# A change to a kernel

A Trainium2 kernel in Tile for eight cores. Each change is traced through the code before it is run; then its result is given, and at the end why.

## The inputs

From the reference program:

~~~python
kernel_name = 'mk_seq_postln_d1_jaxref_r2_3c4de4'
_drawn_inputs = setup_float32
def setup_float32(seed: int=0):
    np.random.seed(seed)
    _w = jnp.asarray
    def _L0_attn_setup():
        import jax, jax.numpy as jnp
        import numpy as np
        B, S, D_IN, D_H = (8, 1024, 512, 512)
        LR = 0.01
        key = jax.random.key(0)
        ks = jax.random.split(key, 6)
        return {'in_seq': jax.random.normal(ks[0], (B, S, D_IN), jnp.float32), 'theta_K': jax.random.normal(ks[1], (D_H, D_IN), jnp.float32) * 0.02, 'theta_V': jax.random.normal(ks[2], (D_H, D_IN), jnp.float32) * 0.02, 'theta_Q': jax.random.normal(ks[3], (D_H, D_IN), jnp.float32) * 0.02, 'W0': jax.random.normal(ks[4], (D_H, D_H), jnp.float32) * 0.02, 'b0': jnp.zeros((D_H,), jnp.float32)}
    _L0_attn_in = _L0_attn_setup()
    def _L0_ffn_setup():
        import jax, jax.numpy as jnp
        import numpy as np
        E = 8
        K = 2
        key = jax.random.key(0)
        ks = jax.random.split(key, 8)
        B, T, d = (4, 1024, 512)
        h = 4 * d // E
        s = 0.02
        X = jax.random.normal(ks[0], (B, T, d), jnp.float32)
        routing_W = jax.random.normal(ks[1], (E, d), jnp.float32) * s
        expert_bias = jnp.zeros((E,), jnp.float32)
        sW1 = jax.random.normal(ks[2], (d, h), jnp.float32) * s
        sb1 = jnp.zeros((h,), jnp.float32)
        sW2 = jax.random.normal(ks[3], (h, d), jnp.float32) * s
        sb2 = jnp.zeros((d,), jnp.float32)
        rW1 = jax.random.normal(ks[4], (E, d, h), jnp.float32) * s
        rb1 = jnp.zeros((E, h), jnp.float32)
        rW2 = jax.random.normal(ks[5], (E, h, d), jnp.float32) * s
        rb2 = jnp.zeros((E, d), jnp.float32)
        return dict(X=X, routing_W=routing_W, expert_bias=expert_bias, sW1=sW1, sb1=sb1, sW2=sW2, sb2=sb2, rW1=rW1, rb1=rb1, rW2=rW2, rb2=rb2)
    _L0_ffn_in = _L0_ffn_setup()
    _d = {'L0_attn_in_seq': _L0_attn_in['in_seq'], 'L0_attn_theta_K': _L0_attn_in['theta_K'], 'L0_attn_theta_V': _L0_attn_in['theta_V'], 'L0_attn_theta_Q': _L0_attn_in['theta_Q'], 'L0_attn_W0': _L0_attn_in['W0'], 'L0_attn_b0': _L0_attn_in['b0'], 'L0_ffn_routing_W': _L0_ffn_in['routing_W'], 'L0_ffn_expert_bias': _L0_ffn_in['expert_bias'], 'L0_ffn_sW1': _L0_ffn_in['sW1'], 'L0_ffn_sb1': _L0_ffn_in['sb1'], 'L0_ffn_sW2': _L0_ffn_in['sW2'], 'L0_ffn_sb2': _L0_ffn_in['sb2'], 'L0_ffn_rW1': _L0_ffn_in['rW1'], 'L0_ffn_rb1': _L0_ffn_in['rb1'], 'L0_ffn_rW2': _L0_ffn_in['rW2'], 'L0_ffn_rb2': _L0_ffn_in['rb2']}
    _x0 = _d['L0_attn_in_seq']
    _d['L0_attn_in_seq'] = jax.random.normal(jax.random.fold_in(jax.random.key(0), 1), (2, 4096, 512), dtype=_x0.dtype)
    del _x0
    return _d
def setup_float32(seed=0):
    import zlib
    import numpy as np
    out = dict(_drawn_inputs(seed))
    spreads = {'L0_attn_b0': (0.0, 0.1),
     'L0_ffn_expert_bias': (0.0, 0.1),
     'L0_ffn_sb1': (0.0, 0.506),
     'L0_ffn_sb2': (0.0, 0.1),
     'L0_ffn_rb1': (0.0, 0.324),
     'L0_ffn_rb2': (0.0, 0.1)}
    factors = {'L0_attn_theta_K': 3.154, 'L0_attn_theta_V': 3.217}
    for name, (base, spread) in spreads.items():
        noise = np.random.default_rng([zlib.crc32(name.encode()), seed]).standard_normal(out[name].shape)
        drawn = base * np.exp(spread * noise) if base else spread * noise
        out[name] = jnp.asarray(drawn.astype(out[name].dtype))
    for name, factor in factors.items():
        out[name] = (out[name] * factor).astype(out[name].dtype)
    return out
def setup_inputs():
    return {k: jnp.asarray(v).astype(jnp.bfloat16) for k, v in setup_float32(0).items()}
~~~

## The kernel

This version passes the check below.

~~~python
import concourse.bass as bass
import concourse.tile as tile
from concourse import mybir
from concourse.libnrt import PhysicalAddress, get_dma_mask_from_physical, logical_to_physical_core_id
BF = mybir.dt.bfloat16
F32 = mybir.dt.float32
U32 = mybir.dt.uint32
ALU = mybir.AluOpType
ACT = mybir.ActivationFunctionType
P = 128
NB = 8
T = NB * P
D = 512
KC = 4
H = 256
E = 8
BETA = 0.01 * 2.0 / D
EPS = 1e-5
GROUPS = [list(range(8))]
SF = KC * 513 + 8
AF = 2 * KC * P + P
def input_shard_spec():
    seg = ("core_b", "hbm")
    return {
        "L0_attn_in_seq": ("core_a", seg, None),
        "L0_attn_theta_V": (seg, None),
        "L0_attn_W0": (seg, None),
        "L0_attn_b0": (seg,),
    }
NARM = 512
def _target(arm, rank):
    lg = arm.logical - arm.logical % 8 + rank
    ph = logical_to_physical_core_id(lg, arm.node_id_4, trn_type="TRN2")
    return ph, PhysicalAddress.from_phys(ph, node_id=arm.node_id_4)
def _engines(arm, ph):
    return [e for e in range(16) if get_dma_mask_from_physical(arm.pa.phys, ph) >> e & 1]
def _mask(engines):
    return sum(1 << e for e in engines)
def kernel(tc, ins, outs):
    nc = tc.nc
    out = outs[0]
    mm = nc.tensor.matmul
    x_in = ins["L0_attn_in_seq"]
    NPIECE = 4
    BP = NB // NPIECE
    res_out = [nc.dram_tensor("res_all%d" % q, [7, BP, P, D], BF) for q in range(NPIECE)]
    flip = [0]
    def evac(dst, src, scale=None, bias=None):
        flip[0] ^= 1
        if flip[0]:
            if scale is None:
                nc.scalar.copy(dst, src)
            else:
                nc.scalar.activation(dst, src, ACT.Copy, scale=scale, bias=bias or 0.0)
        else:
            if scale is None:
                nc.vector.tensor_copy(dst, src)
            elif bias is None:
                nc.vector.tensor_scalar(dst, src, scale, None, op0=ALU.mult)
            else:
                nc.vector.tensor_scalar(dst, src, scale, bias, op0=ALU.mult, op1=ALU.add)
    import contextlib
    es = contextlib.ExitStack()
    with es:
        const = es.enter_context(tc.tile_pool(name="const", bufs=1))
        ps = es.enter_context(tc.tile_pool(name="ps", bufs=8, space=bass.MemoryType.PSUM))
        def pst(shape=(P, 512), dt=F32):
            return ps.tile(list(shape), dt, name="acc", tag="acc")
        xh = const.tile([P, NB, D + 1], BF, name="xh")
        x2 = const.tile([P, NB, D], BF, name="x2")
        x2T = const.tile([P, KC, T], BF, name="x2T")
        W1 = const.tile([P, 9, KC, H], BF, name="W1")
        W2 = const.tile([P, 9, 2, D], BF, name="W2")
        b1 = const.tile([P, 18], F32, name="b1")
        b2 = const.tile([16, D], BF, name="b2")
        rWT = const.tile([P, KC, E], BF, name="rWT")
        eb = const.tile([1, E], BF, name="eb")
        ident = const.tile([P, P], BF, name="ident")
        ones = const.tile([P, P], BF, name="ones")
        sAll = const.tile([P, 4, SF], BF, name="sAll")
        rcv = const.tile([P, 4, AF], BF, name="rcv")
        cc = es.enter_context(tc.collective(
            replica_groups=GROUPS, sems=2 + NPIECE,
            shared_outs=[sAll[:], rcv[:]] + [r[:, :, :, :] for r in res_out]))
        def to_group(dst_of, src_of, sem):
            for arm in tc.SwitchCoreId([mybir.EngineType.Pool], n=NARM):
                rank = arm.logical % 8
                tr = []
                for c in range(4):
                    ph, pa = _target(arm, rank - rank % 4 + c)
                    en = _engines(arm, ph)[c::4]
                    tr.append(bass.RemoteDMATransfer(
                        dma_engine_mask=_mask(en), srcs=[src_of(c)],
                        dsts=[bass.Dst(dst_of(rank % 4), rid=pa.rid, pnc=pa.pnc, write_sem=sem.sem)]))
                cc.remote_dma_fused(tr)
        wk = es.enter_context(tc.tile_pool(name="wk", bufs=2))
        at = tc.tile_pool(name="attn", bufs=1)
        ap_ = at.__enter__()
        thK = ap_.tile([P, KC, D], BF, name="thK")
        thQ = ap_.tile([P, KC, D], BF, name="thQ")
        thV = ap_.tile([P, D], BF, name="thV")
        W0 = ap_.tile([P, D], BF, name="W0")
        b0 = ap_.tile([1, P], BF, name="b0")
        nhalf = const.tile([P, 1], F32, name="nhalf")
        phalf = const.tile([P, 1, 1], F32, name="phalf")
        nc.gpsimd.memset(nhalf[:], -0.5)
        nc.gpsimd.memset(phalf[:], 0.5)
        xv = x_in[0].rearrange("(n p) d -> p n d", p=P)
        for i in range(NB):
            eng = nc.sync if i % 2 == 0 else nc.scalar
            eng.dma_start(out=xh[:, i, 0:D], in_=xv[:, i, :])
            if i == 1:
                nc.sync.dma_start(out=thK[:], in_=ins["L0_attn_theta_K"][:, :].rearrange("(c p) d -> p c d", p=P))
        nc.scalar.dma_start(out=thQ[:], in_=ins["L0_attn_theta_Q"][:, :].rearrange("(c p) d -> p c d", p=P))
        nc.sync.dma_start(out=thV[:], in_=ins["L0_attn_theta_V"][:, :])
        nc.sync.dma_start(out=W0[:], in_=ins["L0_attn_W0"][:, :])
        nc.sync.dma_start(out=b0[:], in_=ins["L0_attn_b0"][None, :])
        nc.gpsimd.memset(ones[:], 1.0)
        nc.gpsimd.memset(xh[:, :, D:D + 1], 1.0)
        nc.gpsimd.affine_select(out=ident[:], in_=ones[:], pattern=[[-1, P]], compare_op=ALU.is_equal,
                                fill=0.0, base=0, channel_multiplier=1)
        maskS = ap_.tile([P, P], F32, name="maskS")
        maskP = ap_.tile([P, P], F32, name="maskP")
        nc.gpsimd.memset(maskS[:], -BETA)
        nc.gpsimd.memset(maskP[:], BETA)
        nc.gpsimd.affine_select(out=maskS[:], in_=maskS[:], pattern=[[1, P]], compare_op=ALU.is_gt,
                                fill=0.0, base=0, channel_multiplier=-1)
        nc.gpsimd.affine_select(out=maskP[:], in_=maskP[:], pattern=[[1, P]], compare_op=ALU.is_ge,
                                fill=0.0, base=0, channel_multiplier=-1)
        def transpose_to(dst, srcs):
            t = pst((P, len(srcs), P), BF)
            for k, s in enumerate(srcs):
                nc.tensor.transpose(t[:, k, :], s, ident[:])
            evac(dst, t[:])
        xT = ap_.tile([P, KC, T], BF, name="xT")
        thKT = ap_.tile([P, KC, D], BF, name="thKT", tag="thT")
        for i in range(NB):
            transpose_to(xT[:, :, i * P:(i + 1) * P], [xh[:, i, k * P:(k + 1) * P] for k in range(KC)])
            if i == 1:
                for c in range(KC):
                    transpose_to(thKT[:, :, c * P:(c + 1) * P], [thK[:, c, k * P:(k + 1) * P] for k in range(KC)])
        KT = ap_.tile([P, KC, T], BF, name="KT")
        Kh = ap_.tile([P, NB, D + 1], BF, name="Kh", tag="Kh")
        nc.gpsimd.memset(Kh[:, :, D:D + 1], 1.0)
        for n in range(2):
            for m in range(KC):
                a = pst()
                for k in range(KC):
                    mm(a[:], lhsT=thKT[:, k, m * P:(m + 1) * P], rhs=xT[:, k, n * 512:(n + 1) * 512],
                       start=(k == 0), stop=(k == KC - 1))
                evac(KT[:, m, n * 512:(n + 1) * 512], a[:])
        AT = ap_.tile([P, 36 * P], BF, name="AT", tag="AT")
        def tri(t, j, t0, w):
            o = (NB * j - j * (j - 1) // 2) * P + t0 - j * P
            return t[:, o:o + w]
        def tri_scores(dst, lT, rT, scale, mask):
            for j in range(NB):
                t0 = j * P
                a = pst((P, P))
                for k in range(KC):
                    mm(a[:], lhsT=lT[:, k, t0:t0 + P], rhs=rT[:, k, t0:t0 + P], start=(k == 0), stop=(k == KC - 1))
                nc.vector.scalar_tensor_tensor(out=tri(dst, j, t0, P), in0=a[:], scalar=1.0, in1=mask[:],
                                               op0=ALU.add, op1=ALU.mult)
            for j in range(NB):
                t0 = (j + 1) * P
                while t0 < T:
                    w = min(512, T - t0)
                    a = pst((P, w))
                    for k in range(KC):
                        mm(a[:], lhsT=lT[:, k, j * P:(j + 1) * P], rhs=rT[:, k, t0:t0 + w],
                           start=(k == 0), stop=(k == KC - 1))
                    evac(tri(dst, j, t0, w), a[:], scale, scale)
                    t0 += w
        tri_scores(AT, KT, KT, -BETA, maskS)
        inv_p = tc.tile_pool(name="inv", bufs=2)
        inv = inv_p.__enter__()
        TT = None
        NT = inv.tile([P, NB, P], BF, name="NT", tag="NT")
        Nn = inv.tile([P, NB, P], BF, name="Nn", tag="Nn")
        TT = inv.tile([P, NB, P], BF, name="TT", tag="TT")
        for j in range(NB):
            nc.gpsimd.tensor_copy(NT[:, j, :], tri(AT, j, j * P, P))
            nc.vector.tensor_tensor(TT[:, j, :], tri(AT, j, j * P, P), ident[:], op=ALU.add)
        for h in range(2):
            transpose_to(Nn[:, 4 * h:4 * h + 4, :], [tri(AT, j, j * P, P) for j in range(4 * h, 4 * h + 4)])
        for lev in range(6):
            NT2 = inv.tile([P, NB, P], BF, name="NT2", tag="NT")
            Nn2 = inv.tile([P, NB, P], BF, name="Nn2", tag="Nn")
            TT2 = inv.tile([P, NB, P], BF, name="TT2", tag="TT")
            for h in range(2):
                js = range(4 * h, 4 * h + 4)
                a = pst((P, 4, P))
                for q, j in enumerate(js):
                    mm(a[:, q, :], lhsT=NT[:, j, :], rhs=Nn[:, j, :], start=True, stop=True)
                evac(Nn2[:, 4 * h:4 * h + 4, :], a[:])
                if lev < 5:
                    a = pst((P, 4, P))
                    for q, j in enumerate(js):
                        mm(a[:, q, :], lhsT=Nn[:, j, :], rhs=NT[:, j, :], start=True, stop=True)
                    evac(NT2[:, 4 * h:4 * h + 4, :], a[:])
            for h in range(2):
                js = range(4 * h, 4 * h + 4)
                a = pst((P, 4, P))
                for q, j in enumerate(js):
                    mm(a[:, q, :], lhsT=Nn2[:, j, :], rhs=TT[:, j, :], start=True, stop=True)
                nc.vector.tensor_tensor(TT2[:, 4 * h:4 * h + 4, :], a[:], TT[:, 4 * h:4 * h + 4, :], op=ALU.add)
            NT, Nn, TT = NT2, Nn2, TT2
        Zx = ap_.tile([P, NB, D + 1], BF, name="Zx")
        halves = [(0, 256), (256, 513)]
        for i in range(NB):
            for (c0, c1) in halves:
                if i == 0:
                    rhs = xh[:, 0, c0:c1]
                else:
                    a = pst((P, c1 - c0))
                    for j in range(i):
                        mm(a[:], lhsT=tri(AT, j, i * P, P), rhs=Zx[:, j, c0:c1], start=(j == 0), stop=(j == i - 1))
                    r = inv.tile([P, 257], BF, name="r", tag="r", bufs=4)
                    nc.vector.tensor_tensor(r[:, 0:c1 - c0], a[:], xh[:, i, c0:c1], op=ALU.add)
                    rhs = r[:, 0:c1 - c0]
                a2 = pst((P, c1 - c0))
                mm(a2[:], lhsT=TT[:, i, :], rhs=rhs, start=True, stop=True)
                nc.scalar.copy(Zx[:, i, c0:c1], a2[:])
        for i in range(NB):
            transpose_to(Kh[:, i, 0:D].rearrange("p (c q) -> p c q", c=KC),
                         [KT[:, k, i * P:(i + 1) * P] for k in range(KC)])
        sS = ap_.tile([P, SF], BF, name="sS")
        nc.gpsimd.memset(sS[:, KC * 513:], 0.0)
        for c in range(KC):
            for (c0, c1) in halves:
                a = pst((P, c1 - c0))
                for i in range(NB):
                    mm(a[:], lhsT=Zx[:, i, c * P:(c + 1) * P], rhs=Kh[:, i, c0:c1], start=(i == 0), stop=(i == NB - 1))
                evac(sS[:, c * 513 + c0:c * 513 + c1], a[:], BETA)
        a = pst((P, 8))
        for c in range(KC):
            for i in range(NB):
                mm(a[:, c:c + 1], lhsT=Kh[:, i, c * P:(c + 1) * P], rhs=Zx[:, i, D:D + 1], start=(i == 0), stop=(i == NB - 1))
        for i in range(NB):
            mm(a[:, 4:5], lhsT=ones[:], rhs=Zx[:, i, D:D + 1], start=(i == 0), stop=(i == NB - 1))
        nc.vector.tensor_scalar(sS[:, KC * 513:KC * 513 + 5], a[:, 0:5], BETA, None, op0=ALU.mult)
        to_group(lambda r: sAll[:, r, :], lambda c: sS[:], cc.sems[0])
        cc.wait_inc(cc.sems[0], 16, acquire=[sAll[:]])
        w0T = ap_.tile([P, KC, P], BF, name="w0T")
        thVT = ap_.tile([P, KC, P], BF, name="thVT")
        transpose_to(w0T[:], [W0[:, k * P:(k + 1) * P] for k in range(KC)])
        transpose_to(thVT[:], [thV[:, k * P:(k + 1) * P] for k in range(KC)])
        Est = ap_.tile([P, KC, P], F32, name="Est")
        Wst = ap_.tile([P, KC, P], F32, name="Wst")
        bst = ap_.tile([P, P], F32, name="bst")
        a = pst((P, KC, P))
        for c in range(KC):
            for k in range(KC):
                mm(a[:, c, :], lhsT=thK[:, k, c * P:(c + 1) * P], rhs=w0T[:, k, :], start=(k == 0), stop=(k == KC - 1))
        nc.vector.tensor_tensor(Est[:], thVT[:], a[:], op=ALU.subtract)
        nc.vector.tensor_copy(Wst[:], w0T[:])
        a = pst((P, P))
        mm(a[:], lhsT=ones[0:1, :], rhs=b0[:], start=True, stop=True)
        nc.vector.tensor_copy(bst[:], a[:])
        thQT = ap_.tile([P, KC, D], BF, name="thQT", tag="thT")
        for c in range(KC):
            transpose_to(thQT[:, :, c * P:(c + 1) * P], [thQ[:, c, k * P:(k + 1) * P] for k in range(KC)])
        QT = ap_.tile([P, KC, T], BF, name="QT")
        for n in range(2):
            for m in range(KC):
                a = pst()
                for k in range(KC):
                    mm(a[:], lhsT=thQT[:, k, m * P:(m + 1) * P], rhs=xT[:, k, n * 512:(n + 1) * 512],
                       start=(k == 0), stop=(k == KC - 1))
                evac(QT[:, m, n * 512:(n + 1) * 512], a[:])
        PT = ap_.tile([P, 36 * P], BF, name="PT")
        tri_scores(PT, KT, QT, BETA, maskP)
        sMy = sAll
        snd = ap_.tile([P, 4, AF], BF, name="snd", tag="Kh")
        for j in range(4):
            Wb = snd[:, j, 0:512].rearrange("p (c q) -> p c q", c=KC)
            Eb = snd[:, j, 512:1024].rearrange("p (c q) -> p c q", c=KC)
            nc.vector.tensor_copy(Eb, Est[:])
            nc.scalar.copy(Wb, Wst[:])
            nc.vector.tensor_copy(snd[:, j, 1024:1152], bst[:])
            if j < 3:
                a = pst((P, KC, P))
                for c in range(KC):
                    for k in range(KC):
                        mm(a[:, c, :], lhsT=sMy[:, j, k * 513 + c * P:k * 513 + (c + 1) * P], rhs=Eb[:, k, :],
                           start=(k == 0), stop=(k == KC - 1))
                ab = pst((P, P))
                for k in range(KC):
                    mm(ab[:], lhsT=sMy[:, j, k * 513 + 512:k * 513 + 513].to_broadcast([P, P]), rhs=Eb[:, k, :],
                       start=(k == 0), stop=(k == KC - 1))
                s1f = inv.tile([P, 8], F32, name="s1f", tag="s1f")
                nc.vector.tensor_scalar(s1f[:, 0:5], sMy[:, j, KC * 513:KC * 513 + 5], -1.0, None, op0=ALU.mult)
                Bm = inv.tile([P, KC, P], F32, name="Bm", tag="Bm")
                Bb = inv.tile([P, KC, P], BF, name="Bb", tag="Bb")
                for c in range(KC):
                    nc.vector.scalar_tensor_tensor(out=Bm[:, c, :], in0=bst[:], scalar=s1f[:, c:c + 1], in1=a[:, c, :],
                                                   op0=ALU.mult, op1=ALU.add)
                nc.scalar.copy(Bb[:], Bm[:])
                a = pst((P, KC, P))
                for c in range(KC):
                    for k in range(KC):
                        mm(a[:, c, :], lhsT=thK[:, k, c * P:(c + 1) * P], rhs=Bb[:, k, :], start=(k == 0), stop=(k == KC - 1))
                nc.vector.tensor_tensor(Est[:], Est[:], a[:], op=ALU.subtract)
                nc.gpsimd.tensor_tensor(Wst[:], Wst[:], Bm[:], op=ALU.add)
                nc.vector.scalar_tensor_tensor(out=ab[:], in0=bst[:], scalar=s1f[:, 4:5], in1=ab[:], op0=ALU.mult, op1=ALU.add)
                nc.vector.tensor_tensor(bst[:], bst[:], ab[:], op=ALU.add)
        to_group(lambda r: rcv[:, r, :], lambda c: snd[:, c, :], cc.sems[1])
        cc.wait_inc(cc.sems[1], 16, acquire=[rcv[:]])
        st = rcv
        PZT = ap_.tile([P, KC, T], BF, name="PZT", tag="AT")
        wrow = ap_.tile([1, T], BF, name="wrow")
        for n in range(2):
            smax = 4 * (n + 1)
            for m in range(KC + 1):
                lo, hi = (m * P, (m + 1) * P) if m < KC else (D, D + 1)
                a = pst((hi - lo, 512))
                for s in range(smax):
                    o = max(0, s * P - n * 512)
                    mm(a[:, o:512], lhsT=Zx[:, s, lo:hi], rhs=tri(PT, s, n * 512 + o, 512 - o),
                       start=(s == 0), stop=(s == smax - 1))
                if m < KC:
                    evac(PZT[:, m, n * 512:(n + 1) * 512], a[:])
                else:
                    nc.scalar.activation(wrow[:, n * 512:(n + 1) * 512], a[:], ACT.Copy, scale=-1.0, bias=1.0)
        def layernorm(dst, y):
            stt = wk.tile([P, 6], F32, name="stt", tag="stt", bufs=4)
            mv = wk.tile([P, 4], F32, name="mv", tag="mv", bufs=4)
            nc.vector.bn_stats(stt[:], y)
            nc.vector.bn_aggr(mv[:, 0:2], stt[:])
            nc.vector.tensor_scalar(mv[:, 1:2], mv[:, 1:2], EPS, None, op0=ALU.add)
            nc.gpsimd.tensor_tensor(mv[:, 2:3], mv[:, 1:2], nhalf[:, 0:1], op=ALU.pow)
            nc.vector.scalar_tensor_tensor(out=mv[:, 3:4], in0=mv[:, 0:1], scalar=-1.0, in1=mv[:, 2:3],
                                           op0=ALU.mult, op1=ALU.mult)
            nc.scalar.activation(dst, y, ACT.Identity, bias=mv[:, 3:4], scale=mv[:, 2:3])
        for i in range(NB):
            a = pst()
            tb = slice(i * P, (i + 1) * P)
            for k in range(KC):
                mm(a[:], lhsT=QT[:, k, tb], rhs=st[:, :, k * P:(k + 1) * P], start=(k == 0), stop=False)
            for k in range(KC):
                mm(a[:], lhsT=PZT[:, k, tb], rhs=st[:, :, 512 + k * P:512 + (k + 1) * P], start=False, stop=False)
            mm(a[:], lhsT=wrow[:, tb], rhs=st[0:1, :, 1024:1152], start=False, stop=True)
            y = wk.tile([P, D], F32, name="y", tag="y", bufs=3)
            nc.vector.tensor_tensor(y[:], a[:], xh[:, i, 0:D], op=ALU.add)
            layernorm(x2[:, i, :], y[:])
            transpose_to(x2T[:, :, tb], [x2[:, i, k * P:(k + 1) * P] for k in range(KC)])
        inv_p.__exit__(None, None, None)
        at.__exit__(None, None, None)
        nc.sync.dma_start(out=W1[:, 0:8], in_=ins["L0_ffn_rW1"][:, :, :].rearrange("e (c p) h -> p e c h", p=P))
        nc.sync.dma_start(out=W1[:, 8], in_=ins["L0_ffn_sW1"][:, :].rearrange("(c p) h -> p c h", p=P))
        nc.scalar.dma_start(out=W2[:, 0:8], in_=ins["L0_ffn_rW2"][:, :, :].rearrange("e (c p) d -> p e c d", p=P))
        nc.scalar.dma_start(out=W2[:, 8], in_=ins["L0_ffn_sW2"][:, :].rearrange("(c p) d -> p c d", p=P))
        nc.sync.dma_start(out=b2[0:8, :], in_=ins["L0_ffn_rb2"][:, :])
        nc.sync.dma_start(out=b2[8:9, :], in_=ins["L0_ffn_sb2"][None, :])
        nc.sync.dma_start(out=eb[:], in_=ins["L0_ffn_expert_bias"][None, :])
        b1r = wk.tile([18, P], BF, name="b1r", bufs=1)
        nc.sync.dma_start(out=b1r[0:16, :], in_=ins["L0_ffn_rb1"][:, :].rearrange("e (c p) -> (e c) p", p=P))
        nc.sync.dma_start(out=b1r[16:18, :], in_=ins["L0_ffn_sb1"][:].rearrange("(c p) -> c p", p=P))
        rWr = wk.tile([E, D], BF, name="rWr", bufs=1)
        nc.sync.dma_start(out=rWr[:], in_=ins["L0_ffn_routing_W"][:, :])
        t = pst((P, 18), BF)
        nc.tensor.transpose(t[:], b1r[:], ident[0:18, 0:18])
        nc.vector.tensor_copy(b1[:], t[:])
        t = pst((P, KC, E), BF)
        for k in range(KC):
            nc.tensor.transpose(t[:, k, :], rWr[:, k * P:(k + 1) * P], ident[0:E, 0:E])
        nc.vector.tensor_copy(rWT[:], t[:])
        fp = es.enter_context(tc.tile_pool(name="ffn", bufs=1))
        L = fp.tile([P, NB, E], F32, name="L")
        gate = fp.tile([P, NB, E], F32, name="gate")
        mask = fp.tile([P, NB, E], F32, name="mask")
        cmb = fp.tile([P, NB, 16], BF, name="cmb")
        cT = fp.tile([16, T], BF, name="cT")
        cbc = fp.tile([P, E, T], BF, name="cbc")
        iota8 = fp.tile([P, E], F32, name="iota8")
        nc.gpsimd.iota(iota8[:], pattern=[[1, E]], base=0, channel_multiplier=0, allow_small_or_imprecise_dtypes=True)
        nc.gpsimd.memset(cmb[:], 0.0)
        nc.gpsimd.memset(cmb[:, :, 8:9], 1.0)
        a = pst((P, NB, E))
        for i in range(NB):
            tb = slice(i * P, (i + 1) * P)
            for k in range(KC):
                mm(a[:, i, :], lhsT=x2T[:, k, tb], rhs=rWT[:, k, :], start=(k == 0), stop=False)
            mm(a[:, i, :], lhsT=ones[0:1, :], rhs=eb[:], start=False, stop=True)
        nc.vector.tensor_copy(L[:], a[:])
        nc.scalar.activation(gate[:], L[:], ACT.Softplus)
        nc.gpsimd.tensor_tensor(gate[:], gate[:], phalf[:].to_broadcast([P, NB, E]), op=ALU.pow)
        for i in range(NB):
            m8 = wk.tile([P, 8], F32, name="m8", tag="m8")
            i8 = wk.tile([P, 8], U32, name="i8", tag="i8")
            f8 = wk.tile([P, 8], F32, name="f8", tag="f8")
            nc.vector.max(m8[:], L[:, i, :])
            nc.vector.max_index(i8[:], m8[:], L[:, i, :])
            nc.vector.tensor_copy(f8[:], i8[:])
            nc.vector.tensor_scalar(mask[:, i, :], iota8[:], f8[:, 0:1], None, op0=ALU.is_equal)
            nc.vector.scalar_tensor_tensor(out=mask[:, i, :], in0=iota8[:], scalar=f8[:, 1:2], in1=mask[:, i, :],
                                           op0=ALU.is_equal, op1=ALU.add)
        nc.vector.tensor_tensor(cmb[:, :, 0:8], gate[:], mask[:], op=ALU.mult)
        for h in range(2):
            t = pst((16, 4, P), BF)
            for q in range(4):
                nc.tensor.transpose(t[:, q, :], cmb[:, 4 * h + q, :], ident[:])
            nc.vector.tensor_copy(cT[:, h * 512:(h + 1) * 512], t[:].rearrange("p a b -> p (a b)"))
        cdr = nc.dram_tensor("cdr", [E, T], BF)
        nc.sync.dma_start(out=cdr[:, :], in_=cT[0:E, :])
        nc.sync.dma_start(out=cbc[:], in_=cdr[:, :].partition_broadcast(P))
        res = fp.tile([P, NB, D], BF, name="res")
        ov = out[:, :, :].rearrange("b s d -> (b s) d").rearrange("(r n p) d -> r n p d", r=8, p=P)
        def send(q):
            sem = cc.sems[2 + q]
            src = res[:, q * BP:(q + 1) * BP, :]
            nc.sync.dma_start(out=ov[0, q * BP:(q + 1) * BP].rearrange("n p d -> p n d"), in_=src)
            for arm in tc.SwitchCoreId([mybir.EngineType.Pool, mybir.EngineType.SP], n=NARM):
                rank = arm.logical % 8
                if rank == 0:
                    cc.wait_inc(sem, 3 * 16 + 4 * 8, acquire=[res_out[q][:, :, :, :]])
                    nc.sync.dma_start(out=ov[1:8, q * BP:(q + 1) * BP], in_=res_out[q][:, :, :, :])
                else:
                    ph, pa = _target(arm, 0)
                    cc.remote_dma(res_out[q][rank - 1].rearrange("n p d -> p n d"), src, remote_sem=sem,
                                  pid=pa.pnc, routing_id=pa.rid, dma_engine_mask=_mask(_engines(arm, ph)))
        hs = None
        for n in range(2):
            hs = fp.tile([P, 18, 512], BF, name="hs", tag="hs", bufs=2)
            for e in [8] + list(range(8)):
                for m in range(2):
                    a = pst()
                    for k in range(KC):
                        mm(a[:], lhsT=W1[:, e, k, m * P:(m + 1) * P], rhs=x2T[:, k, n * 512:(n + 1) * 512],
                           start=(k == 0), stop=(k == KC - 1))
                    q = 2 * e + m
                    if e == 8:
                        nc.scalar.activation(hs[:, q, :], a[:], ACT.Silu, bias=b1[:, q:q + 1])
                    else:
                        hh = wk.tile([P, 512], BF, name="hh", tag="hh", bufs=3)
                        nc.scalar.activation(hh[:], a[:], ACT.Silu, bias=b1[:, q:q + 1])
                        nc.vector.tensor_tensor(hs[:, q, :], hh[:], cbc[:, e, n * 512:(n + 1) * 512], op=ALU.mult)
            for i in range(4 * n, 4 * n + 4):
                a = pst()
                o = (i - 4 * n) * P
                for q in [16, 17] + list(range(16)):
                    mm(a[:], lhsT=hs[:, q, o:o + P], rhs=W2[:, q // 2, q % 2, :], start=(q == 16), stop=False)
                mm(a[:], lhsT=cT[0:9, i * P:(i + 1) * P], rhs=b2[0:9, :], start=False, stop=True)
                y = wk.tile([P, D], F32, name="y", tag="y", bufs=3)
                nc.vector.tensor_tensor(y[:], a[:], x2[:, i, :], op=ALU.add)
                layernorm(res[:, i, :], y[:])
                if i % BP == BP - 1:
                    send(i // BP)
~~~

## The check

Each version is built for the chip and then run in the instruction-level simulator with its race detector on. The run must end, and the outputs must be finite and agree with the reference within bounds. A version can fail by a data race, a semaphore race, a deadlock, NaN or inf, wrong values, a read of memory that it has not written, or a refusal by the build. The simulator fills memory that was never written with NaN and refuses most reads of bytes that still belong to an earlier tile. Tile gives a tile its slot at its first write; tiles of one tag take their slots in the order in which the code first writes them, while other ready work may be reordered; a deadlock over slots is found when the kernel is built.

## Change 1, to the kernel above

~~~diff
--- before.py
+++ after.py
@@ -85,14 +85,10 @@
         def to_group(dst_of, src_of, sem):
             for arm in tc.SwitchCoreId([mybir.EngineType.Pool], n=NARM):
                 rank = arm.logical % 8
-                tr = []
                 for c in range(4):
                     ph, pa = _target(arm, rank - rank % 4 + c)
-                    en = _engines(arm, ph)[c::4]
-                    tr.append(bass.RemoteDMATransfer(
-                        dma_engine_mask=_mask(en), srcs=[src_of(c)],
-                        dsts=[bass.Dst(dst_of(rank % 4), rid=pa.rid, pnc=pa.pnc, write_sem=sem.sem)]))
-                cc.remote_dma_fused(tr)
+                    cc.remote_dma(dst_of(rank % 4), src_of(c), remote_sem=sem, pid=pa.pnc, routing_id=pa.rid,
+                                  dma_engine_mask=_mask(_engines(arm, ph)))
         wk = es.enter_context(tc.tile_pool(name="wk", bufs=2))
         at = tc.tile_pool(name="attn", bufs=1)
         ap_ = at.__enter__()
@@ -102,19 +98,25 @@
         W0 = ap_.tile([P, D], BF, name="W0")
         b0 = ap_.tile([1, P], BF, name="b0")
         nhalf = const.tile([P, 1], F32, name="nhalf")
-        phalf = const.tile([P, 1, 1], F32, name="phalf")
         nc.gpsimd.memset(nhalf[:], -0.5)
-        nc.gpsimd.memset(phalf[:], 0.5)
         xv = x_in[0].rearrange("(n p) d -> p n d", p=P)
-        for i in range(NB):
-            eng = nc.sync if i % 2 == 0 else nc.scalar
+        def ld_x(eng, i):
             eng.dma_start(out=xh[:, i, 0:D], in_=xv[:, i, :])
-            if i == 1:
-                nc.sync.dma_start(out=thK[:], in_=ins["L0_attn_theta_K"][:, :].rearrange("(c p) d -> p c d", p=P))
-        nc.scalar.dma_start(out=thQ[:], in_=ins["L0_attn_theta_Q"][:, :].rearrange("(c p) d -> p c d", p=P))
-        nc.sync.dma_start(out=thV[:], in_=ins["L0_attn_theta_V"][:, :])
-        nc.sync.dma_start(out=W0[:], in_=ins["L0_attn_W0"][:, :])
-        nc.sync.dma_start(out=b0[:], in_=ins["L0_attn_b0"][None, :])
+        ld_x(nc.sync, 0)
+        nc.scalar.dma_start(out=thK[:], in_=ins["L0_attn_theta_K"][:, :].rearrange("(c p) d -> p c d", p=P))
+        for i in range(1, NB):
+            ld_x(nc.sync, i)
+        nc.scalar.dma_start(out=W0[:], in_=ins["L0_attn_W0"][:, :])
+        nc.scalar.dma_start(out=thV[:], in_=ins["L0_attn_theta_V"][:, :])
+        nc.scalar.dma_start(out=b0[:], in_=ins["L0_attn_b0"][None, :])
+        nc.sync.dma_start(out=thQ[:], in_=ins["L0_attn_theta_Q"][:, :].rearrange("(c p) d -> p c d", p=P))
+        nc.sync.dma_start(out=W1[:, 0:8], in_=ins["L0_ffn_rW1"][:, :, :].rearrange("e (c p) h -> p e c h", p=P))
+        nc.sync.dma_start(out=W1[:, 8], in_=ins["L0_ffn_sW1"][:, :].rearrange("(c p) h -> p c h", p=P))
+        nc.sync.dma_start(out=W2[:, 0:8], in_=ins["L0_ffn_rW2"][:, :, :].rearrange("e (c p) d -> p e c d", p=P))
+        nc.sync.dma_start(out=W2[:, 8], in_=ins["L0_ffn_sW2"][:, :].rearrange("(c p) d -> p c d", p=P))
+        nc.sync.dma_start(out=b2[0:8, :], in_=ins["L0_ffn_rb2"][:, :])
+        nc.sync.dma_start(out=b2[8:9, :], in_=ins["L0_ffn_sb2"][None, :])
+        nc.sync.dma_start(out=eb[:], in_=ins["L0_ffn_expert_bias"][None, :])
         nc.gpsimd.memset(ones[:], 1.0)
         nc.gpsimd.memset(xh[:, :, D:D + 1], 1.0)
         nc.gpsimd.affine_select(out=ident[:], in_=ones[:], pattern=[[-1, P]], compare_op=ALU.is_equal,
@@ -149,6 +151,22 @@
                     mm(a[:], lhsT=thKT[:, k, m * P:(m + 1) * P], rhs=xT[:, k, n * 512:(n + 1) * 512],
                        start=(k == 0), stop=(k == KC - 1))
                 evac(KT[:, m, n * 512:(n + 1) * 512], a[:])
+        w0T = ap_.tile([P, KC, P], BF, name="w0T")
+        thVT = ap_.tile([P, KC, P], BF, name="thVT")
+        transpose_to(w0T[:], [W0[:, k * P:(k + 1) * P] for k in range(KC)])
+        transpose_to(thVT[:], [thV[:, k * P:(k + 1) * P] for k in range(KC)])
+        Est = ap_.tile([P, KC, P], F32, name="Est")
+        Wst = ap_.tile([P, KC, P], F32, name="Wst")
+        bst = ap_.tile([P, P], F32, name="bst")
+        a = pst((P, KC, P))
+        for c in range(KC):
+            for k in range(KC):
+                mm(a[:, c, :], lhsT=thK[:, k, c * P:(c + 1) * P], rhs=w0T[:, k, :], start=(k == 0), stop=(k == KC - 1))
+        nc.vector.tensor_tensor(Est[:], thVT[:], a[:], op=ALU.subtract)
+        nc.vector.tensor_copy(Wst[:], w0T[:])
+        a = pst((P, P))
+        mm(a[:], lhsT=ones[0:1, :], rhs=b0[:], start=True, stop=True)
+        nc.vector.tensor_copy(bst[:], a[:])
         AT = ap_.tile([P, 36 * P], BF, name="AT", tag="AT")
         def tri(t, j, t0, w):
             o = (NB * j - j * (j - 1) // 2) * P + t0 - j * P
@@ -240,36 +258,7 @@
             mm(a[:, 4:5], lhsT=ones[:], rhs=Zx[:, i, D:D + 1], start=(i == 0), stop=(i == NB - 1))
         nc.vector.tensor_scalar(sS[:, KC * 513:KC * 513 + 5], a[:, 0:5], BETA, None, op0=ALU.mult)
         to_group(lambda r: sAll[:, r, :], lambda c: sS[:], cc.sems[0])
-        cc.wait_inc(cc.sems[0], 16, acquire=[sAll[:]])
-        w0T = ap_.tile([P, KC, P], BF, name="w0T")
-        thVT = ap_.tile([P, KC, P], BF, name="thVT")
-        transpose_to(w0T[:], [W0[:, k * P:(k + 1) * P] for k in range(KC)])
-        transpose_to(thVT[:], [thV[:, k * P:(k + 1) * P] for k in range(KC)])
-        Est = ap_.tile([P, KC, P], F32, name="Est")
-        Wst = ap_.tile([P, KC, P], F32, name="Wst")
-        bst = ap_.tile([P, P], F32, name="bst")
-        a = pst((P, KC, P))
-        for c in range(KC):
-            for k in range(KC):
-                mm(a[:, c, :], lhsT=thK[:, k, c * P:(c + 1) * P], rhs=w0T[:, k, :], start=(k == 0), stop=(k == KC - 1))
-        nc.vector.tensor_tensor(Est[:], thVT[:], a[:], op=ALU.subtract)
-        nc.vector.tensor_copy(Wst[:], w0T[:])
-        a = pst((P, P))
-        mm(a[:], lhsT=ones[0:1, :], rhs=b0[:], start=True, stop=True)
-        nc.vector.tensor_copy(bst[:], a[:])
-        thQT = ap_.tile([P, KC, D], BF, name="thQT", tag="thT")
-        for c in range(KC):
-            transpose_to(thQT[:, :, c * P:(c + 1) * P], [thQ[:, c, k * P:(k + 1) * P] for k in range(KC)])
-        QT = ap_.tile([P, KC, T], BF, name="QT")
-        for n in range(2):
-            for m in range(KC):
-                a = pst()
-                for k in range(KC):
-                    mm(a[:], lhsT=thQT[:, k, m * P:(m + 1) * P], rhs=xT[:, k, n * 512:(n + 1) * 512],
-                       start=(k == 0), stop=(k == KC - 1))
-                evac(QT[:, m, n * 512:(n + 1) * 512], a[:])
-        PT = ap_.tile([P, 36 * P], BF, name="PT")
-        tri_scores(PT, KT, QT, BETA, maskP)
+        cc.wait_inc(cc.sems[0], 64, acquire=[sAll[:]], expected_ns=7000)
         sMy = sAll
         snd = ap_.tile([P, 4, AF], BF, name="snd", tag="Kh")
         for j in range(4):
@@ -305,8 +294,21 @@
                 nc.vector.scalar_tensor_tensor(out=ab[:], in0=bst[:], scalar=s1f[:, 4:5], in1=ab[:], op0=ALU.mult, op1=ALU.add)
                 nc.vector.tensor_tensor(bst[:], bst[:], ab[:], op=ALU.add)
         to_group(lambda r: rcv[:, r, :], lambda c: snd[:, c, :], cc.sems[1])
-        cc.wait_inc(cc.sems[1], 16, acquire=[rcv[:]])
+        cc.wait_inc(cc.sems[1], 64, acquire=[rcv[:]], expected_ns=4500)
         st = rcv
+        thQT = ap_.tile([P, KC, D], BF, name="thQT", tag="thT")
+        for c in range(KC):
+            transpose_to(thQT[:, :, c * P:(c + 1) * P], [thQ[:, c, k * P:(k + 1) * P] for k in range(KC)])
+        QT = ap_.tile([P, KC, T], BF, name="QT")
+        for n in range(2):
+            for m in range(KC):
+                a = pst()
+                for k in range(KC):
+                    mm(a[:], lhsT=thQT[:, k, m * P:(m + 1) * P], rhs=xT[:, k, n * 512:(n + 1) * 512],
+                       start=(k == 0), stop=(k == KC - 1))
+                evac(QT[:, m, n * 512:(n + 1) * 512], a[:])
+        PT = ap_.tile([P, 36 * P], BF, name="PT")
+        tri_scores(PT, KT, QT, BETA, maskP)
         PZT = ap_.tile([P, KC, T], BF, name="PZT", tag="AT")
         wrow = ap_.tile([1, T], BF, name="wrow")
         for n in range(2):
@@ -332,7 +334,10 @@
             nc.vector.scalar_tensor_tensor(out=mv[:, 3:4], in0=mv[:, 0:1], scalar=-1.0, in1=mv[:, 2:3],
                                            op0=ALU.mult, op1=ALU.mult)
             nc.scalar.activation(dst, y, ACT.Identity, bias=mv[:, 3:4], scale=mv[:, 2:3])
-        for i in range(NB):
+        man = es.enter_context(contextlib.ExitStack())
+        man.enter_context(tc.manual_schedule(engines={mybir.EngineType.PE}))
+        L = wk.tile([P, NB, E], F32, name="L", bufs=1)
+        def attn_out(i):
             a = pst()
             tb = slice(i * P, (i + 1) * P)
             for k in range(KC):
@@ -343,16 +348,12 @@
             y = wk.tile([P, D], F32, name="y", tag="y", bufs=3)
             nc.vector.tensor_tensor(y[:], a[:], xh[:, i, 0:D], op=ALU.add)
             layernorm(x2[:, i, :], y[:])
-            transpose_to(x2T[:, :, tb], [x2[:, i, k * P:(k + 1) * P] for k in range(KC)])
-        inv_p.__exit__(None, None, None)
-        at.__exit__(None, None, None)
-        nc.sync.dma_start(out=W1[:, 0:8], in_=ins["L0_ffn_rW1"][:, :, :].rearrange("e (c p) h -> p e c h", p=P))
-        nc.sync.dma_start(out=W1[:, 8], in_=ins["L0_ffn_sW1"][:, :].rearrange("(c p) h -> p c h", p=P))
-        nc.scalar.dma_start(out=W2[:, 0:8], in_=ins["L0_ffn_rW2"][:, :, :].rearrange("e (c p) d -> p e c d", p=P))
-        nc.scalar.dma_start(out=W2[:, 8], in_=ins["L0_ffn_sW2"][:, :].rearrange("(c p) d -> p c d", p=P))
-        nc.sync.dma_start(out=b2[0:8, :], in_=ins["L0_ffn_rb2"][:, :])
-        nc.sync.dma_start(out=b2[8:9, :], in_=ins["L0_ffn_sb2"][None, :])
-        nc.sync.dma_start(out=eb[:], in_=ins["L0_ffn_expert_bias"][None, :])
+        def attn_T(i):
+            transpose_to(x2T[:, :, i * P:(i + 1) * P], [x2[:, i, k * P:(k + 1) * P] for k in range(KC)])
+        for i in range(NB):
+            attn_out(i)
+            if i >= 2:
+                attn_T(i - 2)
         b1r = wk.tile([18, P], BF, name="b1r", bufs=1)
         nc.sync.dma_start(out=b1r[0:16, :], in_=ins["L0_ffn_rb1"][:, :].rearrange("e (c p) -> (e c) p", p=P))
         nc.sync.dma_start(out=b1r[16:18, :], in_=ins["L0_ffn_sb1"][:].rearrange("(c p) -> c p", p=P))
@@ -365,46 +366,63 @@
         for k in range(KC):
             nc.tensor.transpose(t[:, k, :], rWr[:, k * P:(k + 1) * P], ident[0:E, 0:E])
         nc.vector.tensor_copy(rWT[:], t[:])
+        inv_p.__exit__(None, None, None)
+        at.__exit__(None, None, None)
         fp = es.enter_context(tc.tile_pool(name="ffn", bufs=1))
-        L = fp.tile([P, NB, E], F32, name="L")
         gate = fp.tile([P, NB, E], F32, name="gate")
         mask = fp.tile([P, NB, E], F32, name="mask")
         cmb = fp.tile([P, NB, 16], BF, name="cmb")
         cT = fp.tile([16, T], BF, name="cT")
         cbc = fp.tile([P, E, T], BF, name="cbc")
+        res = fp.tile([P, NB, D], BF, name="res")
         iota8 = fp.tile([P, E], F32, name="iota8")
         nc.gpsimd.iota(iota8[:], pattern=[[1, E]], base=0, channel_multiplier=0, allow_small_or_imprecise_dtypes=True)
         nc.gpsimd.memset(cmb[:], 0.0)
         nc.gpsimd.memset(cmb[:, :, 8:9], 1.0)
-        a = pst((P, NB, E))
-        for i in range(NB):
-            tb = slice(i * P, (i + 1) * P)
-            for k in range(KC):
-                mm(a[:, i, :], lhsT=x2T[:, k, tb], rhs=rWT[:, k, :], start=(k == 0), stop=False)
-            mm(a[:, i, :], lhsT=ones[0:1, :], rhs=eb[:], start=False, stop=True)
-        nc.vector.tensor_copy(L[:], a[:])
-        nc.scalar.activation(gate[:], L[:], ACT.Softplus)
-        nc.gpsimd.tensor_tensor(gate[:], gate[:], phalf[:].to_broadcast([P, NB, E]), op=ALU.pow)
-        for i in range(NB):
-            m8 = wk.tile([P, 8], F32, name="m8", tag="m8")
-            i8 = wk.tile([P, 8], U32, name="i8", tag="i8")
-            f8 = wk.tile([P, 8], F32, name="f8", tag="f8")
-            nc.vector.max(m8[:], L[:, i, :])
-            nc.vector.max_index(i8[:], m8[:], L[:, i, :])
-            nc.vector.tensor_copy(f8[:], i8[:])
-            nc.vector.tensor_scalar(mask[:, i, :], iota8[:], f8[:, 0:1], None, op0=ALU.is_equal)
-            nc.vector.scalar_tensor_tensor(out=mask[:, i, :], in0=iota8[:], scalar=f8[:, 1:2], in1=mask[:, i, :],
-                                           op0=ALU.is_equal, op1=ALU.add)
-        nc.vector.tensor_tensor(cmb[:, :, 0:8], gate[:], mask[:], op=ALU.mult)
-        for h in range(2):
-            t = pst((16, 4, P), BF)
-            for q in range(4):
-                nc.tensor.transpose(t[:, q, :], cmb[:, 4 * h + q, :], ident[:])
-            nc.vector.tensor_copy(cT[:, h * 512:(h + 1) * 512], t[:].rearrange("p a b -> p (a b)"))
-        cdr = nc.dram_tensor("cdr", [E, T], BF)
-        nc.sync.dma_start(out=cdr[:, :], in_=cT[0:E, :])
-        nc.sync.dma_start(out=cbc[:], in_=cdr[:, :].partition_broadcast(P))
-        res = fp.tile([P, NB, D], BF, name="res")
+        hs = [fp.tile([P, 18, 512], BF, name="hs%d" % n) for n in range(2)]
+        def gate_h(n, e, m):
+            q = 2 * e + m
+            nc.vector.tensor_tensor(hs[n][:, q, :], hs[n][:, q, :], cbc[:, e, n * 512:(n + 1) * 512], op=ALU.mult)
+        def ffn1(n, e, gated=True):
+            for m in range(2):
+                a = pst()
+                for k in range(KC):
+                    mm(a[:], lhsT=W1[:, e, k, m * P:(m + 1) * P], rhs=x2T[:, k, n * 512:(n + 1) * 512],
+                       start=(k == 0), stop=(k == KC - 1))
+                q = 2 * e + m
+                nc.scalar.activation(hs[n][:, q, :], a[:], ACT.Silu, bias=b1[:, q:q + 1])
+                if e < 8 and gated:
+                    gate_h(n, e, m)
+        def routing(blocks):
+            i0, i1 = blocks[0], blocks[-1] + 1
+            a = pst((P, len(blocks), E))
+            for i in blocks:
+                tb = slice(i * P, (i + 1) * P)
+                for k in range(KC):
+                    mm(a[:, i - i0, :], lhsT=x2T[:, k, tb], rhs=rWT[:, k, :], start=(k == 0), stop=False)
+                mm(a[:, i - i0, :], lhsT=ones[0:1, :], rhs=eb[:], start=False, stop=True)
+            nc.vector.tensor_copy(L[:, i0:i1, :], a[:])
+            for i in blocks:
+                m8 = wk.tile([P, 8], F32, name="m8", tag="m8")
+                i8 = wk.tile([P, 8], U32, name="i8", tag="i8")
+                f8 = wk.tile([P, 8], F32, name="f8", tag="f8")
+                nc.vector.max(m8[:], L[:, i, :])
+                nc.vector.max_index(i8[:], m8[:], L[:, i, :])
+                nc.vector.tensor_copy(f8[:], i8[:])
+                nc.vector.tensor_scalar(mask[:, i, :], iota8[:], f8[:, 0:1], None, op0=ALU.is_equal)
+                nc.vector.scalar_tensor_tensor(out=mask[:, i, :], in0=iota8[:], scalar=f8[:, 1:2], in1=mask[:, i, :],
+                                               op0=ALU.is_equal, op1=ALU.add)
+        def combine_T():
+            for h in range(2):
+                t = pst((16, 4, P), BF)
+                for q in range(4):
+                    nc.tensor.transpose(t[:, q, :], cmb[:, 4 * h + q, :], ident[:])
+                nc.vector.tensor_copy(cT[:, h * 512:(h + 1) * 512], t[:].rearrange("p a b -> p (a b)"))
+            cdr = nc.dram_tensor("cdr", [E, T], BF)
+            for h in range(2):
+                nc.sync.dma_start(out=cdr[:, h * 512:(h + 1) * 512], in_=cT[0:E, h * 512:(h + 1) * 512])
+                nc.sync.dma_start(out=cbc[:, :, h * 512:(h + 1) * 512],
+                                  in_=cdr[:, h * 512:(h + 1) * 512].partition_broadcast(P))
         ov = out[:, :, :].rearrange("b s d -> (b s) d").rearrange("(r n p) d -> r n p d", r=8, p=P)
         def send(q):
             sem = cc.sems[2 + q]
@@ -419,30 +437,41 @@
                     ph, pa = _target(arm, 0)
                     cc.remote_dma(res_out[q][rank - 1].rearrange("n p d -> p n d"), src, remote_sem=sem,
                                   pid=pa.pnc, routing_id=pa.rid, dma_engine_mask=_mask(_engines(arm, ph)))
-        hs = None
-        for n in range(2):
-            hs = fp.tile([P, 18, 512], BF, name="hs", tag="hs", bufs=2)
-            for e in [8] + list(range(8)):
-                for m in range(2):
-                    a = pst()
-                    for k in range(KC):
-                        mm(a[:], lhsT=W1[:, e, k, m * P:(m + 1) * P], rhs=x2T[:, k, n * 512:(n + 1) * 512],
-                           start=(k == 0), stop=(k == KC - 1))
-                    q = 2 * e + m
-                    if e == 8:
-                        nc.scalar.activation(hs[:, q, :], a[:], ACT.Silu, bias=b1[:, q:q + 1])
-                    else:
-                        hh = wk.tile([P, 512], BF, name="hh", tag="hh", bufs=3)
-                        nc.scalar.activation(hh[:], a[:], ACT.Silu, bias=b1[:, q:q + 1])
-                        nc.vector.tensor_tensor(hs[:, q, :], hh[:], cbc[:, e, n * 512:(n + 1) * 512], op=ALU.mult)
-            for i in range(4 * n, 4 * n + 4):
-                a = pst()
-                o = (i - 4 * n) * P
-                for q in [16, 17] + list(range(16)):
-                    mm(a[:], lhsT=hs[:, q, o:o + P], rhs=W2[:, q // 2, q % 2, :], start=(q == 16), stop=False)
-                mm(a[:], lhsT=cT[0:9, i * P:(i + 1) * P], rhs=b2[0:9, :], start=False, stop=True)
-                y = wk.tile([P, D], F32, name="y", tag="y", bufs=3)
-                nc.vector.tensor_tensor(y[:], a[:], x2[:, i, :], op=ALU.add)
-                layernorm(res[:, i, :], y[:])
-                if i % BP == BP - 1:
-                    send(i // BP)
+        def ffn2(i):
+            n = i // 4
+            a = pst()
+            o = (i - 4 * n) * P
+            for q in [16, 17] + list(range(16)):
+                mm(a[:], lhsT=hs[n][:, q, o:o + P], rhs=W2[:, q // 2, q % 2, :], start=(q == 16), stop=False)
+            mm(a[:], lhsT=cT[0:9, i * P:(i + 1) * P], rhs=b2[0:9, :], start=False, stop=True)
+            y = wk.tile([P, D], F32, name="y", tag="y", bufs=3)
+            nc.vector.tensor_tensor(y[:], a[:], x2[:, i, :], op=ALU.add)
+            layernorm(res[:, i, :], y[:])
+        routing([0, 1, 2, 3])
+        attn_T(6)
+        ffn1(0, 8)
+        attn_T(7)
+        routing([4, 5, 6, 7])
+        nc.scalar.activation(gate[:], L[:], ACT.Softplus)
+        nc.scalar.activation(gate[:], gate[:], ACT.Sqrt)
+        nc.vector.tensor_tensor(cmb[:, :, 0:8], gate[:], mask[:], op=ALU.mult)
+        ffn1(0, 0, False)
+        ffn1(0, 1, False)
+        combine_T()
+        for e in range(2):
+            for m in range(2):
+                gate_h(0, e, m)
+        for e in range(2, 8):
+            ffn1(0, e)
+        ffn1(1, 8)
+        for i in range(4):
+            ffn2(i)
+            if i % BP == BP - 1:
+                send(i // BP)
+        for e in range(8):
+            ffn1(1, e)
+        for i in range(4, 8):
+            ffn2(i)
+            if i % BP == BP - 1:
+                send(i // BP)
+        man.close()
~~~

### Trace

**Step 1. The hunks in order.**
- `to_group`: one fused transfer over engine subsets `[c::4]` becomes four `cc.remote_dma` calls with full masks; touches `sems[0]`, `sems[1]`, `sAll`, `rcv`.
- Loads: `phalf` goes; x, `thK`, `W0`, `thV`, `b0`, `thQ` change queue; `W1`, `W2`, `b2`, `eb` load at the start.
- `w0T`, `thVT`, `Est`, `Wst`, `bst` move up before `AT`.
- The waits become 64 with `expected_ns`; `thQT`, `QT`, `PT` move after the second wait.
- `manual_schedule` on PE; `L` moves to `wk`; the attention output splits into `attn_out` and `attn_T`, lagging by two.
- Pool exits move after the `rWT` copy.
- FFN: `hs` becomes two named tiles, `hh` goes, gating is in place, routing comes in two halves, and the power 0.5 becomes `ACT.Sqrt`.
- `cdr`/`cbc` travel in two halves; the FFN order is written out; `man.close()`.

**Step 2. Does 64 match the increments?** The passing `send` waits for `3 * 16 + 4 * 8`, so ranks 1 to 3 contribute 16 each and 4 to 7 contribute 8 each: one increment per engine in the mask. The passing `to_group` used `[c::4]`, four of 16 engines per destination, and four senders gave 4*4 = 16. Now each of four senders in the group, self included, uses all its engines: 4*16 = 64. Sender 0 contributes 16 to receiver 2, sender 2 to itself 16, and so on. Only the full total meets the wait, so no subset of senders can pass it. `sems[0]` and `sems[1]` each carry one round. The Trainium skill's DMA page on completion says that an engine's increment lands after that engine's data, so 64 means all four slices have landed. This closes on the arithmetic.

**Step 3. Legality of the new transfer.** `cc.remote_dma(dst_of(rank % 4), src_of(c), remote_sem=sem, pid=..., routing_id=..., dma_engine_mask=...)` has the argument form of the call in `send`. The slice is `sAll[:, r, :]`, 128 rows of 2060*2 = 4120 bytes, against `sS[:]` of that shape; then `rcv[:, r, :]` against `snd[:, c, :]`, both 1152 columns. The switch lists only Pool; `send` adds SP, where rank 0 also issues `nc.sync.dma_start`. Which engine issues `remote_dma` is not printed.

**Step 4. Are the early loads clobbered?** `W1`, `W2`, `b2`, `eb` are `const` tiles, written nowhere else. `b2` rows 0:8 and 8:9 are loaded and `b2[0:9, :]` read. All x blocks still arrive: `ld_x(nc.sync, 0)` then 1 to 7. The ones column comes from `memset(xh[:, :, D:D + 1])`. No removed load is missing.

**Step 5. Moved projections.** `w0T` reads `W0`, `thVT` reads `thV`, `Est` reads `thK` and `w0T`, `bst` reads `ones` and `b0`; every producer is printed above. Nothing rewrites `Est` before the `j` loop: `nc.vector.tensor_copy(Eb, Est[:])` is its first reader. Vector takes one PSUM operand, `a`, in the subtraction, as the rule on PSUM inputs demands.

**Step 6. Shared tags with one slot.** Tag `thT`: `thKT` is last read for `KT`, long before `thQT` is first written. Tag `Kh`: `snd` is first written in the `j` loop; the last `Kh` reads are the `sS` matmuls and the `lhsT=Kh[...]` column sums, both earlier in code and dependent on nothing in the loop. Tag `AT`: `AT` is last read in the `Zx` loop, and `PZT` comes later. `QT` and `PT` keep their own slots. No cycle arises.

**Step 7. Does a local queue need peers in a circle?** Before `wait_inc(cc.sems[0], 64, ...)` each core has sent its own `sS`, which needs no received data. The second send needs only round one. `QT` and `PT` now sit below both waits but no send reads them. Each wait is met by work that precedes it on the peers.

**Step 8. Fixed PE order.** Could PE stand at an instruction whose input needs a later PE instruction? Loop: i=0 and i=1 run `attn_out` only; i=2 adds `attn_T(0)`; i=5 adds `attn_T(3)`; i=7 adds `attn_T(5)`. Then the `b1r` and `rWr` transposes. `routing([0, 1, 2, 3])` reads blocks 0 to 3, done. `attn_T(6)`, then `ffn1(0, 8)` reads columns 0:512, done. `attn_T(7)` precedes `routing([4..7])`, which reads blocks 4 to 7. `combine_T` needs `cmb`, which needs `gate` and `mask`, thus both routings, done. `ffn1(1, 8)` reads columns 512:1024, done. `ffn2(0)` needs all of `hs[0]` and its gates, including the late `gate_h(0, 0..1, m)`; these need `cbc`, which needs `combine_T`, earlier. `ffn2(4)` needs `ffn1(1, 7)`, earlier.

**Step 9. PSUM slots under that order.** Eight `acc` slots. With `ffn1(0, 0, False)` the consumer is the Silu alone, so a slot frees without `cbc`. Gated `ffn1(0, 2)` also frees its slot at the Silu; the multiply works on SBUF. `combine_T` slots free at the copy into `cT`. No slot's release hangs on a later PE instruction.

**Step 10. Are the `hs` tiles one slot?** If `hs0` and `hs1` shared a tag in the `bufs=1` pool, `ffn1(1, 8)` would need `hs[0]` released before `ffn2(0)`, a deadlock. The tiles carry different names, `"hs%d" % n`, and no tag. The default follows the name if the builder takes it from `name=`; that derivation is not printed. This remains a small residual doubt.

**Step 11. Gating in place.** `hs[n][:, q, :]` is input and output at equal addresses. For n=0, e=0 and 1 skip the gate and get it once afterwards; e=2 to 7 get it once; n=1, e=0 to 7 once; e=8 never. The Silu result was already rounded to BF16 in `hh`, so values agree.

**Step 12. Routing, root and DRAM copy.** `pst((P, 4, E))` with index `i - i0` is 0 to 3; `L[:, 4:8, :]` receives the second half. Each group starts, finishes, and only then the next starts, so clearing the bank's bits harms no open sum. `m8`, `i8`, `f8` as before. Softplus is positive, so Sqrt is defined; the skill's ScalarE page measures errors of tens of ULP, far below BF16. `cdr` halves are written and read with the same column slices, on one queue; queue order is no completion order, but the read of `cdr` is a traced dependency on the preceding write, which Tile turns into a wait.

**Step 13. Space at the attention peak.** const: about 88,900 bytes. attn: 88,872. inv: 12,288 + 2,176 + 64 + 4,096 + 2,048 = 20,672. wk: y 6,144, b1r 256, rWr 1,024, L 256, small tiles about 450. Total about 206,600 against about 212,800; over 6,000 remain. Afterwards ffn needs about 65,000 in the freed space.

**Step 14. Pool reuse.** `inv` and `at` now exit after the last `attn_out`, whose reads of `QT`, `PZT`, `rcv`, `wrow` precede on PE. Early `iota` and `memset` into ffn tiles must wait for the release of `attn`, which depends on earlier work only. `L` lives in `wk`, outlasting both.

**Step 15. Weighing.** Nothing followed ended in a fault. The riskiest new access is the read of `sAll` after full-mask sends, closed by `cc.wait_inc(cc.sems[0], 64, acquire=[sAll[:]], expected_ns=7000)`. Next is the fixed PE order, closed by the placement of `attn_T(7)` before `routing([4, 5, 6, 7])`. The `hs` tag and the builder's `manual_schedule` handling are residual. The forecast is a pass.

Verdict before the run: it passes the check (chance of passing: 80 in 100).

### Result

The version passed the check.

## Why change 1 passed

A near version read memory that it had not written, or went out of bounds:

~~~text
concourse.bass_interp.WorkerFailure: Worker process crashed during simulation: 3 (exit code 1), 4 (exit code 1), 5 (exit code 1), 6 (exit code 1), 7 (exit code 1), 8 (exit code 1)
Worker 3 raised RuntimeError: Attempt to read data for sbuf tensor cbc_5762 (id: 119) accessed memory that's potentially conflicting with
- thK_122 (line 95, id: 19)
(The other workers' errors are in this exception's `raised`, and on stderr.)
~~~

From that version to this one:

~~~diff
--- before.py
+++ after.py
@@ -381,5 +381,8 @@
         nc.gpsimd.memset(cmb[:, :, 8:9], 1.0)
         hs = [fp.tile([P, 18, 512], BF, name="hs%d" % n) for n in range(2)]
-        def ffn1(n, e):
+        def gate_h(n, e, m):
+            q = 2 * e + m
+            nc.vector.tensor_tensor(hs[n][:, q, :], hs[n][:, q, :], cbc[:, e, n * 512:(n + 1) * 512], op=ALU.mult)
+        def ffn1(n, e, gated=True):
             for m in range(2):
                 a = pst()
@@ -389,6 +392,6 @@
                 q = 2 * e + m
                 nc.scalar.activation(hs[n][:, q, :], a[:], ACT.Silu, bias=b1[:, q:q + 1])
-                if e < 8:
-                    nc.vector.tensor_tensor(hs[n][:, q, :], hs[n][:, q, :], cbc[:, e, n * 512:(n + 1) * 512], op=ALU.mult)
+                if e < 8 and gated:
+                    gate_h(n, e, m)
         def routing(blocks):
             i0, i1 = blocks[0], blocks[-1] + 1
@@ -453,7 +456,10 @@
         nc.scalar.activation(gate[:], gate[:], ACT.Sqrt)
         nc.vector.tensor_tensor(cmb[:, :, 0:8], gate[:], mask[:], op=ALU.mult)
-        ffn1(0, 0)
-        ffn1(0, 1)
+        ffn1(0, 0, False)
+        ffn1(0, 1, False)
         combine_T()
+        for e in range(2):
+            for m in range(2):
+                gate_h(0, e, m)
         for e in range(2, 8):
             ffn1(0, e)
~~~

The easiest place to break is the gate read of `cbc`, whose only writer is the second DMA of each half in `combine_T`. That DMA needs `cT`, hence `cmb`, `gate`, `mask` and both `routing` calls. Two routed expert passes are written before `combine_T()`, and they stay safe through `ffn1(0, 0, False)` and `ffn1(0, 1, False)`. With `if e < 8 and gated:` false they run only the matmuls and the Silu. The four `gate_h(0, e, m)` calls come after `combine_T()`, so each read of `cbc` follows its write in the code and Tile orders it as read after write.

The near version called `ffn1(0, 0)` and `ffn1(0, 1)` there, and the multiply by `cbc[:, e, n * 512:(n + 1) * 512]` stood ahead of any write. A read traced before the write has no producer to wait for. The message fits: a read of `cbc_5762` met bytes that still belong to `thK_122`, a tile of the closed `attn` pool. The instruction is likely the gate of `ffn1(0, 0)`, as the message does not name it. The deciding rule comes from the code order and the check's refusal to read an earlier tile's bytes. In the starting kernel, the `cbc` DMA stood ahead of the whole expert loop.

On a chip. No chip run of this version is shown, and a pass in the simulator leaves that open.

The trace in hindsight. The forecast was right. Steps 8 and 11 decided it: step 8 puts the late `gate_h` calls after `combine_T`, and step 11 counts each gate once. Neither states that an ungated call is what keeps `cbc` from being read before its write, and step 15 ranks the `sAll` read as riskiest instead. The recounts agree: four senders times 16 engines is 64, attn is 88,872 bytes, inv is 20,672, and the total of about 206,600 leaves over 6,000. Step 10 rested on how a tag follows `name=`, step 3 on the unprinted issuing engine; the passing run shows that neither doubt broke the build or the simulated run, though it does not print the issuing engine.

To carry over. When an expert pass is moved ahead of the code that writes its gate tile, check in code order that every read of that tile still follows its first write.
